# A change to a kernel

A Trainium2 kernel in Tile for eight cores. Each change is traced through the code before it is run; then its result is given, and at the end why.

## The inputs

From the reference program:

~~~python
kernel_name = 'mk_metaformer_d1_conv_nchw512_42a2f5'
~~~

The reference program's inputs, by name, type and shape, before any split over the cores:

~~~text
x: bfloat16 [16, 512, 32, 32]
L0_conv_w_qkv: bfloat16 [1536, 512]
L0_conv_w_proj: bfloat16 [512, 512]
L0_conv_b_proj: bfloat16 [512]
L0_ffn_fc1_w: bfloat16 [2048, 512]
L0_ffn_fc1_b: bfloat16 [2048]
L0_ffn_fc2_w: bfloat16 [256, 2048]
L0_ffn_fc2_b: bfloat16 [256]
~~~

## The kernel

This version passes the check below.

~~~python
from contextlib import ExitStack
import numpy as np
import concourse.bass as bass
from concourse import mybir
from concourse.libnrt import ArmIdentity, get_dma_mask_from_physical
from concourse.masks import make_identity
F32 = mybir.dt.float32
BF = mybir.dt.bfloat16
AF = mybir.ActivationFunctionType
OP = mybir.AluOpType
AX = mybir.AxisListType
ENG = mybir.EngineType
CORES = ("core_a", "core_b", "hbm")
C = 512
N = 1024
NCH = 2
CT = N // NCH
CF = CT // 2
def input_shard_spec():
    return {
        "x": (CORES, None, None, None),
        "L0_conv_w_proj": (CORES, None),
        "L0_ffn_fc1_w": (CORES, None),
        "L0_ffn_fc2_w": (None, CORES),
    }
def _interp_tables():
    pos = np.linspace(0.0, 1.0, C, dtype=np.float32) * np.float32(C // 2 - 1)
    i0 = np.clip(np.floor(pos).astype(np.int32), 0, C // 2 - 2)
    w = (pos - i0).astype(np.float32)
    wa = w.copy()
    wb = (1.0 - w).astype(np.float32)
    wa[0], wb[0] = 1.0, 0.0
    wa[C - 1], wb[C - 1] = 0.0, 1.0
    return np.broadcast_to(np.stack([wa, wb])[None], (128, 2, C)).copy()
def kernel(tc, ins, outs):
    nc = tc.nc
    out = outs[0].rearrange("b (p k) h w -> b p k (h w)", k=4)
    oth = outs[0].rearrange("(r b) (p k) h w -> b p r k (h w)", b=2, k=4)
    xin = ins["x"].rearrange("b (p k) h w -> b p k (h w)", k=4)
    groups = [list(range(8))]
    phys = {ArmIdentity(i, n=128).logical: ArmIdentity(i, n=128).pa for i in range(128)}
    tabs = nc.inline_tensor(_interp_tables(), name="interp_tab")
    stage = nc.dram_tensor("stage", [NCH, 2, 128, 7, 2 * CT], BF)
    with (
        tc.sbuf_pool(name="const", bufs=1) as cp,
        tc.sbuf_pool(name="big", bufs=1) as bp,
        tc.sbuf_pool(name="work", bufs=2) as wp,
        tc.psum_pool(name="pa", bufs=4) as pa,
        tc.psum_pool(name="pk", bufs=2) as pk,
    ):
        bstack = ExitStack()
        sp = bstack.enter_context(tc.sbuf_pool(name="startup", bufs=1))
        wn = sp.tile([128, 12, C], BF, name="wn")
        wq = ins["L0_conv_w_qkv"].rearrange("(t p) c -> p t c", p=128)
        xt = [bp.tile([128, 4, N], BF, name=f"xt{b}") for b in range(2)]
        nc.sync.dma_start(out=wn[:, 0:4], in_=wq[:, 0:4])
        nc.scalar.dma_start(out=xt[0][:, :, 0:512], in_=xin[0][:, :, 0:512])
        nc.sync.dma_start(out=wn[:, 8:12], in_=wq[:, 8:12])
        nc.scalar.dma_start(out=xt[0][:, :, 512:1024], in_=xin[0][:, :, 512:1024])
        f1n = sp.tile([128, 2, C], BF, name="f1n")
        nc.sync.dma_start(out=f1n[:], in_=ins["L0_ffn_fc1_w"].rearrange("(t p) c -> p t c", p=128))
        tab = sp.tile([128, 2, C], F32, name="tab")
        nc.sync.dma_start(out=tab[:], in_=tabs[:])
        nc.sync.dma_start(out=wn[:, 4:8], in_=wq[:, 4:8])
        f2n = sp.tile([128, 2, 256], BF, name="f2n")
        nc.sync.dma_start(out=f2n[:], in_=ins["L0_ffn_fc2_w"].rearrange("(p m) h -> p m h", m=2))
        pjn = sp.tile([64, C], BF, name="pjn")
        nc.sync.dma_start(out=pjn[:], in_=ins["L0_conv_w_proj"][:, :])
        bpj = cp.tile([128, 4], BF, name="bpj")
        nc.sync.dma_start(out=bpj[:], in_=ins["L0_conv_b_proj"].rearrange("(p k) -> p k", k=4))
        b1n = cp.tile([16, 128], BF, name="b1n")
        nc.sync.dma_start(out=b1n[:], in_=ins["L0_ffn_fc1_b"].rearrange("(m p) -> m p", p=128))
        b2n = cp.tile([128, 2], BF, name="b2n")
        nc.sync.dma_start(out=b2n[:], in_=ins["L0_ffn_fc2_b"].rearrange("(p m) -> p m", m=2))
        nc.sync.dma_start(out=xt[1][:], in_=xin[1])
        ident = cp.tile([128, 128], BF, name="ident")
        make_identity(nc, ident[:])
        ones = cp.tile([128, 128], BF, name="ones")
        nc.gpsimd.memset(ones[:], 1.0)
        ones32 = cp.tile([128, 128], F32, name="ones32")
        nc.gpsimd.memset(ones32[:], 1.0)
        scr = cp.tile([128, 2], F32, name="scr")
        mhalf = cp.tile([128, 8], F32, name="mhalf")
        nc.gpsimd.memset(mhalf[:], -0.5)
        bd = [cp.tile([128, 4, 128], BF, name=f"bd{b}") for b in range(2)]
        for b in range(2):
            nc.gpsimd.memset(bd[b][:], 0.0)
        wT = cp.tile([128, 4, 3 * C], BF, name="wT")
        rs = cp.tile([128, 12], F32, name="rs")
        def wsum(t, eng):
            if eng is nc.vector:
                rm = wp.tile([128, 1], F32, name="rm")
                nc.vector.tensor_reduce(rm[:], wn[:, t], AX.X, OP.add)
                nc.vector.tensor_scalar(rs[:, t:t + 1], rm[:], 1.0 / C, None, OP.mult)
            else:
                junk = sp.tile([128, C], BF, name="junk", bufs=2)
                nc.scalar.activation(junk[:], wn[:, t], AF.Copy, scale=1.0 / C, accum_out=rs[:, t:t + 1])
        def wsub(t):
            nc.vector.tensor_scalar(wn[:, t], wn[:, t], rs[:, t:t + 1], None, OP.subtract)
        def wtr(g):
            pt = pa.tile([128, 4, 2, 128], BF, name="a")
            for j in range(2):
                for k in range(4):
                    nc.tensor.transpose(pt[:, k, j], wn[:, 2 * g + j, k::4], ident[:])
            dst = wT[:, :, 256 * g:256 * g + 256]
            src = pt[:].rearrange("p k j d -> p k (j d)")
            if g in (0, 4):
                nc.vector.tensor_copy(dst, src)
            else:
                nc.scalar.copy(dst, src)
        mine = sp.tile([128, 1280], BF, name="mine")
        every = cp.tile([128, 8, 1280], BF, name="every")
        pm = cp.tile([128, 128], BF, name="pm")
        qid = cp.tile([128, 128], BF, name="qid")
        b1 = cp.tile([128, 16], F32, name="b1")
        b2 = cp.tile([128, 2], F32, name="b2")
        bp32 = cp.tile([128, 4], F32, name="bp32")
        def shared_prep():
            fA = sp.tile([128, 2, C + 2], F32, name="fA")
            fB = sp.tile([128, 2, C + 2], F32, name="fB")
            w1 = sp.tile([128, 2, 256], F32, name="w1")
            nc.gpsimd.memset(fA[:, :, 0:1], 0.0)
            nc.gpsimd.memset(fB[:, :, C:C + 1], 0.0)
            for t in range(2):
                nc.gpsimd.tensor_tensor(fA[:, t, 1:C + 1], f1n[:, t], tab[:, 0], OP.mult)
                nc.gpsimd.tensor_tensor(fB[:, t, 0:C], f1n[:, t], tab[:, 1], OP.mult)
            return fA, fB, w1
        def shared_adds(fA, fB, w1, i):
            if i == 0:
                nc.gpsimd.tensor_tensor(w1[:], fA[:, :, 0:C:2], fA[:, :, 1:C:2], OP.add)
            if i == 1:
                nc.gpsimd.tensor_tensor(w1[:], w1[:], fB[:, :, 1:C:2], OP.add)
            if i == 2:
                nc.gpsimd.tensor_tensor(w1[:], w1[:], fB[:, :, 2:C + 2:2], OP.add)
        def shared_prep2(fA, fB, w1):
            w1b = sp.tile([128, 2, 256], BF, name="w1b")
            f1s = sp.tile([128, 2], F32, name="f1s")
            nc.vector.tensor_reduce(f1s[:], w1[:], AX.X, OP.add)
            f1m = sp.tile([128, 2], F32, name="f1m")
            nc.vector.tensor_scalar(f1m[:], f1s[:], 1.0 / 256, None, OP.mult)
            for t in range(2):
                nc.vector.tensor_scalar(w1b[:, t], w1[:, t], f1m[:, t:t + 1], 0.5, OP.subtract, OP.mult)
            return w1b
        def shared_gather(w1b):
            pw = pa.tile([128, 1024], BF, name="a")
            for t in range(2):
                for j in range(2):
                    o = (t * 2 + j) * 128
                    nc.tensor.transpose(pw[:, o:o + 128], w1b[:, t, j::2], ident[:])
                    nc.tensor.transpose(pw[:, 512 + o:512 + o + 128], f2n[:, j, 128 * t:128 * t + 128], ident[:])
            nc.vector.tensor_copy(mine[:, 0:512], pw[:, 0:512])
            nc.vector.tensor_scalar(mine[:, 512:1024], pw[:, 512:1024], 0.5, None, OP.mult)
            pw2 = pa.tile([128, 4, 64], BF, name="a")
            for k in range(4):
                nc.tensor.transpose(pw2[:, k], pjn[:, 128 * k:128 * k + 128], ident[0:64, 0:64])
            nc.vector.tensor_copy(mine[:, 1024:1280], pw2[:].rearrange("p k o -> p (k o)"))
            with tc.collective(replica_groups=groups, shared_outs=[every[:]], sems=1) as cc:
                inc = cc.remote_dma_broadcast_einops(every[:], mine[:], remote_sem=cc.sems[0], repeat="R p f -> S p R f")
                cc.wait_inc(cc.sems[0], inc, acquire=[every[:]])
        def consts():
            pb = pa.tile([128, 16], BF, name="a")
            nc.tensor.transpose(pb[:], b1n[:], ident[0:16, 0:16])
            nc.vector.tensor_copy(b1[:], pb[:])
            nc.vector.tensor_scalar(b2[:], b2n[:], 0.5, None, OP.mult)
            nc.vector.tensor_copy(bp32[:], bpj[:])
            iv = ident[:].rearrange("p (f t) -> p f t", t=2)
            pv = pm[:].rearrange("p (f t) -> p f t", t=2)
            nc.vector.tensor_tensor(pv[:, :, 0:1], iv[:, :, 0:1], iv[:, :, 1:2], OP.subtract)
            nc.vector.tensor_tensor(pv[:, :, 1:2], iv[:, :, 1:2], iv[:, :, 0:1], OP.subtract)
            nc.vector.tensor_scalar(pm[:], pm[:], 0.5, None, OP.mult)
            nc.vector.tensor_scalar(qid[:], ident[:], -0.25, None, OP.mult)
        def w1T(h, j):
            o = ((h % 2) * 2 + j) * 128
            return every[:, h // 2, o:o + 128]
        def w2T(h, m):
            o = 512 + ((h % 2) * 2 + m) * 128
            return every[:, h // 2, o:o + 128]
        def pjT(pair):
            return every[:, :, 1024 + 64 * pair:1024 + 64 * pair + 64]
        def rsqrt_small(st, eps, tag):
            mv = wp.tile([128, 2, 4], F32, name=f"mv{tag}")
            nc.vector.tensor_scalar(mv[:], st[:], 1.0 / C, None, OP.mult)
            var = wp.tile([128, 4], F32, name=f"var{tag}")
            nc.vector.tensor_tensor(var[:], mv[:, 0], mv[:, 0], OP.mult)
            nc.vector.tensor_tensor(var[:], mv[:, 1], var[:], OP.subtract)
            nc.vector.tensor_scalar(var[:], var[:], 0.0, eps, OP.max, OP.add)
            r = wp.tile([128, 4], F32, name=f"r{tag}", bufs=4)
            nc.gpsimd.tensor_tensor(r[:], var[:], mhalf[:, 0:4], OP.pow)
            return r, mv
        r1 = {}
        xrt = {}
        sq1, rbs1, std = {}, {}, {}
        def SQ(b, i, ks_=(0, 2)):
            s = slice(512 * i, 512 * i + 512)
            if 0 in ks_:
                sq1[b, i] = wp.tile([128, 4, 512], BF, name="sq", bufs=2)
            sq = sq1[b, i]
            for k in ks_:
                if b == 0 and k == 2:
                    nc.vector.tensor_tensor(sq[:, 2:4], xt[b][:, 2:4, s], xt[b][:, 2:4, s], OP.mult)
                else:
                    nc.scalar.activation(sq[:, k:k + 2], xt[b][:, k:k + 2, s], AF.Square)
        def ST(b, i):
            sq = sq1[b, i]
            st = pa.tile([128, 2, 4], F32, name="a")
            for t in range(4):
                for k in range(4):
                    nc.tensor.matmul(st[:, 0, t:t + 1], lhsT=xt[b][:, k, 512 * i + 128 * t:512 * i + 128 * t + 128],
                                     rhs=ones[:, 0:1], start=k == 0, stop=k == 3)
            for t in range(4):
                for k in range(4):
                    nc.tensor.matmul(st[:, 1, t:t + 1], lhsT=sq[:, k, 128 * t:128 * t + 128],
                                     rhs=ones[:, 0:1], start=k == 0, stop=k == 3)
            std[b, i] = st
        def ST2(b, i):
            r1[b, i], _ = rsqrt_small(std[b, i], 1e-6, "a")
        def RBdg(b, i, eng):
            r = r1[b, i]
            if b == 0:
                dg = wp.tile([128, 4, 128], F32, name="dg", bufs=1)
                for t in range(4):
                    eng.tensor_scalar(dg[:, t], ident[:], r[:, t:t + 1], None, OP.mult)
            else:
                dg = wp.tile([128, 2, 4, 128], BF, name="dg", bufs=1)
                rh = wp.tile([128, 4], BF, name="rh", bufs=1)
                r2 = wp.tile([128, 2, 4], F32, name="r2", bufs=1)
                eng.tensor_copy(rh[:], r[:])
                eng.tensor_copy(r2[:, 0], rh[:])
                eng.tensor_tensor(r2[:, 1], r[:], r2[:, 0], OP.subtract)
                for q in range(2):
                    for t in range(4):
                        eng.tensor_scalar(dg[:, q, t], ident[:], r2[:, q, t:t + 1], None, OP.mult)
            rbs1[b, i] = dg
        def RB(b, i):
            dg = rbs1[b, i]
            pbt = pa.tile([128, 512], F32, name="a")
            if b == 0:
                nc.tensor.matmul(pbt[:], lhsT=ones32[:], rhs=dg[:].rearrange("p t n -> p (t n)"), start=True, stop=True)
            else:
                for q in range(2):
                    nc.tensor.matmul(pbt[:], lhsT=ones[:], rhs=dg[:, q].rearrange("p t n -> p (t n)"), start=q == 0, stop=q == 1)
            if i == 0:
                xrt[b] = bp.tile([128, 4, N], BF, name="xr")
            rbs = wp.tile([128, 512], F32, name="rbs")
            nc.scalar.copy(rbs[:], pbt[:])
            rbs1[b, i] = rbs
        def XR(b, i, k, eng):
            s = slice(512 * i, 512 * i + 512)
            eng.tensor_tensor(xrt[b][:, k, s], xt[b][:, k, s], rbs1[b, i][:], OP.mult)
        qe, vs, ke, ks, qsd, vtd, we = {}, {}, {}, {}, {}, {}, {}
        qpd, vpd, smd = {}, {}, {}
        def Tp(b, t):
            x = xt[b]
            if t == 0:
                qe[b] = bp.tile([128, 8, 512], BF, name="qe")
                vs[b] = bp.tile([128, 8, 512], BF, name="vs")
            xs = [x[:, k, 128 * t:128 * t + 128] for k in range(4)]
            qp = pa.tile([128, 8, 64], F32, name="a")
            for k in range(4):
                nc.tensor.matmul(qp[:].rearrange("p h c -> p (h c)"), lhsT=xs[k], rhs=wT[:, k, 0:512], start=k == 0, stop=k == 3)
            vp = pa.tile([128, 512], F32, name="a")
            for k in range(4):
                nc.tensor.matmul(vp[:], lhsT=xs[k], rhs=wT[:, k, 1024:1536], start=k == 0, stop=k == 3)
            qpd[b, t], vpd[b, t] = qp, vp
        def Td(b, t):
            qp = qpd[b, t]
            mx = wp.tile([128, 8], F32, name="mx")
            nc.vector.tensor_reduce(mx[:], qp[:], AX.X, OP.max)
            qs = wp.tile([128, 8, 64], F32, name="qs", bufs=4)
            nc.vector.tensor_tensor(qs[:], qp[:], mx[:].unsqueeze(2).to_broadcast([128, 8, 64]), OP.subtract)
            qsd[b, t] = qs
        def Ta(b, t):
            nc.scalar.activation(vs[b][:, t], vpd[b, t][:], AF.Copy, scale=r1[b, t // 4][:, t % 4:t % 4 + 1])
        def Ex(b, t):
            nc.scalar.activation(qe[b][:, t], qsd[b, t][:].rearrange("p h c -> p (h c)"), AF.Exp, scale=r1[b, t // 4][:, t % 4:t % 4 + 1])
        def Sm(b, t):
            sm = wp.tile([128, 8], F32, name="sm_", bufs=4)
            nc.vector.tensor_reduce(sm[:], qe[b][:, t].rearrange("p (h c) -> p h c", h=8), AX.X, OP.add)
            nc.vector.reciprocal(sm[:], sm[:])
            vh = vs[b][:, t].rearrange("p (h c) -> p h c", h=8)
            nc.gpsimd.tensor_tensor(vh, vh, sm[:].unsqueeze(2).to_broadcast([128, 8, 64]), OP.mult)
        def T(b, t, ex=True):
            Tp(b, t)
            if ex and t:
                Ex(b, t - 1)
            Td(b, t)
            Ta(b, t)
            if ex and t:
                Sm(b, t - 1)
        kpd = {}
        def Kp(b, m, hs=(0, 1)):
            if m == 0 and 0 in hs:
                ke[b] = bp.tile([128, 4, N], BF, name="ke")
                ks[b] = wp.tile([128, 4], F32, name="ks")
            if 0 in hs:
                kpd[b, m] = pk.tile([128, N], F32, name="k")
            kp = kpd[b, m]
            for i in hs:
                for k in range(4):
                    nc.tensor.matmul(kp[:, 512 * i:512 * i + 512], lhsT=wT[:, k, 512 + 128 * m:640 + 128 * m],
                                     rhs=xrt[b][:, k, 512 * i:512 * i + 512], start=k == 0, stop=k == 3)
        def Kd(b, m):
            kp = kpd[b, m]
            km = wp.tile([128, 1], F32, name="km")
            nc.vector.tensor_reduce(km[:], kp[:], AX.X, OP.max, negate=True)
            nc.scalar.activation(ke[b][:, m], kp[:], AF.Exp, bias=km[:], accum_out=ks[b][:, m:m + 1])
        def K(b, m):
            Kp(b, m)
            Kd(b, m)
        def QV(b):
            for g in range(2):
                qv = pa.tile([128, 2, 128], F32, name="a")
                ms = slice(2 * g, 2 * g + 2)
                for i in range(2):
                    w = slice(128 * (2 * g + i), 128 * (2 * g + i) + 128)
                    for t in range(8):
                        nc.tensor.matmul(qv[:, i], lhsT=qe[b][:, t, w], rhs=vs[b][:, t, w], start=t == 0, stop=t == 7)
                nc.vector.tensor_copy(bd[b][0:64, ms, 0:64], qv[0:64, :, 0:64])
                nc.vector.tensor_copy(bd[b][64:128, ms, 64:128], qv[64:128, :, 64:128])
        rkd = {}
        def WE(b, ms=range(4)):
            if 0 in ms:
                rkd[b] = wp.tile([128, 4], F32, name="rk")
                nc.vector.reciprocal(rkd[b][:], ks[b][:])
                we[b] = wp.tile([128, 4, 4, 128], BF, name="we", bufs=1)
            rk = rkd[b]
            for m in ms:
                wep = pa.tile([128, 8, 64], F32, name="a")
                nc.tensor.matmul(wep[:], lhsT=bd[b][:, m], rhs=pjT(m), start=True, stop=True)
                src = wep[:].rearrange("d r o -> d (r o)").rearrange("d (p m) -> d m p", m=4)
                if m % 2:
                    nc.scalar.activation(we[b][:, m], src, AF.Copy, scale=rk[:, m:m + 1])
                else:
                    nc.vector.tensor_scalar(we[b][:, m], src, rk[:, m:m + 1], None, OP.mult)
        s2d, sqd, r2d, mrd, lld, based, ecd, rpd = {}, {}, {}, {}, {}, {}, {}, {}
        def Y(b, ch, mts, q=True):
            n0 = ch * CT
            tt = xt[b][:, :, n0:n0 + CT]
            if 0 in mts:
                sqd[b, ch] = wp.tile([128, 4, CT], BF, name="sq", bufs=2)
                s2d[b, ch] = wp.tile([128, 2, CT], BF, name="s2")
            sq, s2 = sqd[b, ch], s2d[b, ch]
            for mt in mts:
                yp = pa.tile([128, CT], F32, name="a")
                for m in range(4):
                    nc.tensor.matmul(yp[:], lhsT=we[b][:, m, mt], rhs=ke[b][:, m, n0:n0 + CT], start=m == 0, stop=m == 3)
                nc.vector.scalar_tensor_tensor(tt[:, mt], yp[:], bp32[:, mt:mt + 1], tt[:, mt], OP.add, OP.add)
                if q:
                    Yq(b, ch, (mt,))
                if mt % 2:
                    nc.vector.tensor_tensor(s2[:, mt // 2], tt[:, mt - 1], tt[:, mt], OP.add)
        def Yq(b, ch, mts):
            for mt in mts:
                nc.scalar.activation(sqd[b, ch][:, mt], xt[b][:, mt, ch * CT:ch * CT + CT], AF.Square)
        def S(b, ch):
            s2, sq = s2d[b, ch], sqd[b, ch]
            st = pa.tile([128, 2, 4], F32, name="a")
            for t in range(4):
                for k in range(2):
                    nc.tensor.matmul(st[:, 0, t:t + 1], lhsT=s2[:, k, 128 * t:128 * t + 128], rhs=ones[:, 0:1], start=k == 0, stop=k == 1)
            for t in range(4):
                for k in range(4):
                    nc.tensor.matmul(st[:, 1, t:t + 1], lhsT=sq[:, k, 128 * t:128 * t + 128], rhs=ones[:, 0:1], start=k == 0, stop=k == 3)
            r2d[b, ch] = rsqrt_small(st, 1e-5, "b")
        def gelu_table():
            nc.scalar.activation(scr[:, 0:1], mhalf[:, 0:1], AF.Gelu)
        def exp_table():
            nc.scalar.activation(scr[:, 1:2], mhalf[:, 0:1], AF.Exp)
        def S2(b, ch):
            r2, mv2 = r2d[b, ch]
            mr = wp.tile([128, 4], F32, name="mr")
            nc.vector.tensor_tensor(mr[:], mv2[:, 0], r2[:], OP.mult)
            dr = wp.tile([128, 4, 128], BF, name="dr", bufs=2)
            dm = wp.tile([128, 4, 128], BF, name="dm", bufs=2)
            for t in range(4):
                nc.vector.tensor_scalar(dr[:, t], ident[:], r2[:, t:t + 1], None, OP.mult)
            for t in range(4):
                nc.vector.tensor_scalar(dm[:, t], pm[:], mr[:, t:t + 1], None, OP.mult)
            r2d[b, ch] = (dr, dm)
        def B(b, ch):
            n0 = ch * CT
            tt = xt[b][:, :, n0:n0 + CT]
            dr, dm = r2d[b, ch]
            s2 = s2d[b, ch]
            if (b, ch) == (0, 0):
                bt = pk.tile([128, 2, CT], F32, name="k")
                rp, mp = bt[:, 0], bt[:, 1]
            else:
                rp = pa.tile([128, CT], F32, name="a")[:]
                mp = pa.tile([128, CT], F32, name="a")[:]
            nc.tensor.matmul(rp, lhsT=ones[:], rhs=dr[:].rearrange("p t n -> p (t n)"), start=True, stop=True)
            nc.tensor.matmul(mp, lhsT=ones[:], rhs=dm[:].rearrange("p t n -> p (t n)"), start=True, stop=True)
            for j in range(2):
                nc.vector.tensor_tensor(s2[:, j], s2[:, j], rp, OP.mult)
            ll = wp.tile([128, 2, CF], BF, name="ll")
            nc.vector.tensor_tensor(ll[:], s2[:, :, 0::2], s2[:, :, 1::2], OP.add)
            lld[b, ch], rpd[b, ch] = ll, (rp, mp)
        r1d = {}
        def Bc(b, ch, dve=False):
            rp, mp = rpd[b, ch]
            r1b = wp.tile([128, CT], BF, name="r1b")
            md = wp.tile([128, CT], BF, name="md")
            if dve:
                nc.vector.tensor_scalar(r1b[:], rp, 1.0, None, OP.add)
                nc.vector.tensor_copy(md[:], mp)
            else:
                nc.scalar.activation(r1b[:], rp, AF.Copy, bias=1.0)
                nc.scalar.copy(md[:], mp)
            r1d[b, ch], mrd[b, ch] = r1b, md
        def Bb(b, ch):
            tt = xt[b][:, :, ch * CT:ch * CT + CT]
            base = wp.tile([128, 2, 4, CF], BF, name="base")
            r1v = r1d[b, ch][:].rearrange("p (s n) -> p s n", s=2)
            for k in range(4):
                nc.gpsimd.tensor_tensor(base[:, :, k], tt[:, k].rearrange("p (s n) -> p s n", s=2), r1v, OP.mult)
            based[b, ch] = base
        htd, fod = {}, {}
        HF = CF // 2
        HTB = 2
        def cols(sub):
            return slice(0, CF) if sub is None else slice(HF * sub, HF * sub + HF)
        LAG = 3
        pend = []
        def fc2():
            b, ch, h, sub, cs_ = pend.pop(0)
            fo, fs = fod[b, ch, sub], cs_
            for m in range(2):
                if h == 0:
                    nc.tensor.matmul(fo[:, m, fs], lhsT=qid[:], rhs=lld[b, ch][:, m, cs_], start=True, stop=False)
                nc.tensor.matmul(fo[:, m, fs], lhsT=w2T(h, m), rhs=htd[b, ch][:, h, cs_], start=False, stop=h == 15)
        def F(b, ch, hs=range(16), sub=None):
            cs_ = cols(sub)
            ll = lld[b, ch]
            for h in hs:
                if h == 0:
                    if not sub:
                        htd[b, ch] = wp.tile([128, 16, CF], BF, name="ht", bufs=HTB)
                    fod[b, ch, sub] = pk.tile([128, 2, 512], F32, name="k")
                hp = pa.tile([128, cs_.stop - cs_.start], F32, name="a")
                for j in range(2):
                    nc.tensor.matmul(hp[:], lhsT=w1T(h, j), rhs=ll[:, j, cs_], start=j == 0, stop=j == 1)
                nc.scalar.activation(htd[b, ch][:, h, cs_], hp[:], AF.Gelu, bias=b1[:, h:h + 1])
                pend.append((b, ch, h, sub, cs_))
                if len(pend) > LAG:
                    fc2()
        def flush():
            while pend:
                fc2()
        def Ra(b, ch, sub=None, js=(0, 1)):
            md, fo = mrd[b, ch], fod[b, ch, sub]
            if not sub and 0 in js:
                ed[b, ch] = wp.tile([128, 2, 2, CF], BF, name="e", bufs=1)
            e = ed[b, ch]
            for s in range(2) if sub is None else (sub,):
                for j in js:
                    nc.vector.scalar_tensor_tensor(
                        e[:, s, j].rearrange("p (f t) -> p f t", t=2),
                        fo[:, j, HF * s:HF * s + HF].unsqueeze(2).to_broadcast([128, HF, 2]), b2[:, j:j + 1],
                        md[:, CF * s:CF * s + CF].rearrange("p (f t) -> p f t", t=2), OP.add, OP.subtract)
        def Rb(b, ch, sub=None, js=(0, 1)):
            e, base = ed[b, ch], based[b, ch]
            for s in range(2) if sub is None else (sub,):
                js_ = slice(js[0], js[-1] + 1)
                bs = base[:, s].rearrange("p (j k) n -> p j k n", j=2)[:, js_]
                nc.vector.tensor_tensor(bs, bs, e[:, s, js_].unsqueeze(2).to_broadcast([128, len(js), 2, CF]), OP.add)
        def R(b, ch, sub=None):
            if sub is None:
                Ra(b, ch)
                Rb(b, ch)
            else:
                for j in range(2):
                    Ra(b, ch, sub, (j,))
                    Rb(b, ch, sub, (j,))
        ed = {}
        def D(b, ch, s):
            n0 = ch * CT + s * CF
            res = based[b, ch]
            parts = ((0, 4),) if b == 0 else ((0, 2), (2, 4))
            sems = cs.sems[2 * ch + s:2 * ch + s + 1] if b == 0 else cs.sems[4 + 4 * ch + 2 * s:6 + 4 * ch + 2 * s]
            for arm in tc.SwitchCoreId([ENG.Pool, ENG.SP], n=128):
                rank = arm.logical % 8
                dst = phys[arm.logical - rank]
                def mask(k):
                    return get_dma_mask_from_physical(phys[arm.logical - rank + k].phys, dst.phys)
                def land(j):
                    return stage[ch][s] if b == 0 else stg[:, ch, s, j]
                if rank:
                    for j, (k0, k1) in enumerate(parts):
                        cs.remote_dma(land(j)[:, rank - 1], res[:, s, k0:k1].rearrange("p k n -> p (k n)"), remote_sem=sems[j],
                                      pid=dst.pnc, routing_id=dst.rid, dma_engine_mask=mask(rank))
                else:
                    nc.sync.dma_start(out=out[b, :, :, n0:n0 + CF], in_=res[:, s])
                    if (b, ch, s) == (0, 0, 0):
                        cs.wait_entry_barrier(synchronizes=[stage[:], stg[:]])
                    for j, (k0, k1) in enumerate(parts):
                        cs.wait_inc(sems[j], sum(bin(mask(k)).count("1") for k in range(1, 8)), acquire=[land(j)])
                        for k in range(k0, k1):
                            nc.sync.dma_start(out=oth[b][:, 1:8, k, n0:n0 + CF], in_=land(j)[:, :, CF * (k - k0):CF * (k - k0) + CF])
        v, g, A = nc.vector, nc.gpsimd, nc.scalar
        with tc.manual_schedule(engines={ENG.PE, ENG.Activation, ENG.DVE, ENG.Pool}):
            wsum(0, A)
            wsum(2, v)
            wsum(1, A)
            wsum(3, A)
            wsub(0)
            wsub(1)
            wsub(2)
            wsub(3)
            SQ(0, 0)
            wtr(0)
            wsum(9, A)
            wtr(1)
            ST(0, 0)
            wsum(11, A)
            wsum(8, v)
            wsub(8)
            wsum(10, v)
            wsub(9)
            wsub(10)
            wsub(11)
            ST2(0, 0)
            wtr(4)
            wtr(5)
            SQ(0, 1)
            T(0, 0)
            RBdg(0, 0, v)
            fw = shared_prep()
            Tp(0, 1)
            wsum(4, A)
            Ex(0, 0)
            ST(0, 1)
            Td(0, 1)
            Ta(0, 1)
            Sm(0, 0)
            ST2(0, 1)
            wsum(5, A)
            T(0, 2)
            shared_adds(*fw, 0)
            RB(0, 0)
            wsub(4)
            wsub(5)
            wsum(6, A)
            T(0, 3)
            wtr(2)
            wsum(7, A)
            RBdg(0, 1, v)
            XR(0, 0, 0, v)
            XR(0, 0, 1, v)
            XR(0, 0, 2, g)
            XR(0, 0, 3, g)
            T(0, 4)
            shared_adds(*fw, 1)
            wsub(6)
            wsub(7)
            RB(0, 1)
            SQ(1, 0, (0,))
            XR(0, 1, 2, g)
            XR(0, 1, 3, g)
            T(0, 5)
            shared_adds(*fw, 2)
            wtr(3)
            XR(0, 1, 0, v)
            XR(0, 1, 1, v)
            SQ(1, 0, (2,))
            T(0, 6)
            SQ(1, 1, (0,))
            K(0, 0)
            w1b = shared_prep2(*fw)
            T(0, 7)
            SQ(1, 1, (2,))
            ST(1, 0)
            Ex(0, 7)
            K(0, 1)
            shared_gather(w1b)
            bstack.close()
            stg = bstack.enter_context(tc.sbuf_pool(name="stgp", bufs=1)).tile([128, NCH, 2, 2, 7, CT], BF, name="stg")
            ST2(1, 0)
            Sm(0, 7)
            K(0, 2)
            ST(1, 1)
            K(0, 3)
            ST2(1, 1)
            consts()
            RBdg(1, 0, g)
            QV(0)
            T(1, 0)
            WE(0)
            Y(0, 0, (0, 1))
            RB(1, 0)
            RBdg(1, 1, g)
            T(1, 1)
            Y(0, 0, (2, 3))
            T(1, 2)
            RB(1, 1)
            S(0, 0)
            for k in range(2):
                XR(1, 0, k, g)
            T(1, 3)
            S2(0, 0)
            Tp(1, 4)
            Ex(1, 3)
            gelu_table()
            B(0, 0)
            Td(1, 4)
            Ta(1, 4)
            Bc(0, 0)
            Tp(1, 5)
            Sm(1, 3)
            Td(1, 5)
            Ta(1, 5)
            Bb(0, 0)
            with tc.collective(replica_groups=groups, shared_outs=[stage[:], stg[:]], sems=6 * NCH) as cs:
                F(0, 0, hs=range(0, 3))
                Y(0, 1, (0, 1))
                F(0, 0, hs=range(3, 6))
                Y(0, 1, (2, 3))
                F(0, 0, hs=range(6, 10))
                S(0, 1)
                for k in range(2, 4):
                    XR(1, 0, k, g)
                T(1, 6, ex=False)
                F(0, 0, hs=range(10, 12))
                S2(0, 1)
                F(0, 0, hs=range(12, 14))
                B(0, 1)
                for k in range(4):
                    XR(1, 1, k, g)
                F(0, 0, hs=range(14, 16))
                T(1, 7, ex=False)
                Bc(0, 1)
                F(0, 1, hs=range(0, 6), sub=0)
                R(0, 0)
                D(0, 0, 0)
                Bb(0, 1)
                F(0, 1, hs=range(6, 16), sub=0)
                exp_table()
                Ex(1, 4)
                Ex(1, 5)
                Kp(1, 0, (0,))
                flush()
                Ra(0, 1, 0)
                Kp(1, 0, (1,))
                Ex(1, 6)
                Kp(1, 1)
                Kd(1, 0)
                Ex(1, 7)
                Sm(1, 4)
                Kp(1, 2)
                Kd(1, 1)
                Sm(1, 5)
                Sm(1, 6)
                Sm(1, 7)
                D(0, 0, 1)
                Kp(1, 3)
                Kd(1, 2)
                Kd(1, 3)
                QV(1)
                WE(1)
                gelu_table()
                Y(1, 0, (0, 1))
                Rb(0, 1, 0)
                D(0, 1, 0)
                Y(1, 0, (2, 3))
                F(0, 1, hs=range(0, 8), sub=1)
                S(1, 0)
                Y(1, 1, (0,), q=False)
                F(0, 1, hs=range(8, 11), sub=1)
                Yq(1, 1, (0,))
                F(0, 1, hs=range(11, 16), sub=1)
                S2(1, 0)
                B(1, 0)
                Y(1, 1, (1,), q=False)
                flush()
                Bc(1, 0)
                Yq(1, 1, (1,))
                Y(1, 1, (2,), q=False)
                F(1, 0, hs=range(0, 3), sub=0)
                Ra(0, 1, 1)
                Rb(0, 1, 1)
                D(0, 1, 1)
                Bb(1, 0)
                Yq(1, 1, (2,))
                F(1, 0, hs=range(3, 7), sub=0)
                Y(1, 1, (3,), q=False)
                F(1, 0, hs=range(7, 11), sub=0)
                Yq(1, 1, (3,))
                F(1, 0, hs=range(11, 15), sub=0)
                S(1, 1)
                F(1, 0, hs=range(15, 16), sub=0)
                F(1, 0, hs=range(0, 4), sub=1)
                R(1, 0, 0)
                D(1, 0, 0)
                S2(1, 1)
                F(1, 0, hs=range(4, 11), sub=1)
                B(1, 1)
                F(1, 0, hs=range(11, 14), sub=1)
                Bc(1, 1, dve=True)
                Bb(1, 1)
                F(1, 0, hs=range(14, 16), sub=1)
                F(1, 1, hs=range(0, 4), sub=0)
                R(1, 0, 1)
                D(1, 0, 1)
                F(1, 1, hs=range(4, 16), sub=0)
                F(1, 1, hs=range(0, 4), sub=1)
                R(1, 1, 0)
                D(1, 1, 0)
                F(1, 1, hs=range(4, 16), sub=1)
                flush()
                R(1, 1, 1)
                D(1, 1, 1)
        bstack.close()
~~~

## The check

Each version is built for the chip and then run in the instruction-level simulator with its race detector on. The run must end, and the outputs must be finite and agree with the reference within bounds. A version can fail by a data race, a semaphore race, a deadlock, NaN or inf, wrong values, a read of memory that it has not written, or a refusal by the build. The simulator fills memory that was never written with NaN and refuses most reads of bytes that still belong to an earlier tile. Tile gives a tile its slot at its first write; tiles of one tag take their slots in the order in which the code first writes them, while other ready work may be reordered; a deadlock over slots is found when the kernel is built.

## Change 1, to the kernel above

~~~diff
--- before.py
+++ after.py
@@ -177,15 +177,17 @@
             return every[:, h // 2, o:o + 128]
         def pjT(pair):
             return every[:, :, 1024 + 64 * pair:1024 + 64 * pair + 64]
-        def rsqrt_small(st, eps, tag):
-            mv = wp.tile([128, 2, 4], F32, name=f"mv{tag}")
-            nc.vector.tensor_scalar(mv[:], st[:], 1.0 / C, None, OP.mult)
+        def rsqrt_small(st, eps, tag, mean=False):
             var = wp.tile([128, 4], F32, name=f"var{tag}")
-            nc.vector.tensor_tensor(var[:], mv[:, 0], mv[:, 0], OP.mult)
-            nc.vector.tensor_tensor(var[:], mv[:, 1], var[:], OP.subtract)
+            nc.vector.scalar_tensor_tensor(var[:], st[:, 0], -1.0 / (C * C), st[:, 0], OP.mult, OP.mult)
+            nc.vector.scalar_tensor_tensor(var[:], st[:, 1], 1.0 / C, var[:], OP.mult, OP.add)
             nc.vector.tensor_scalar(var[:], var[:], 0.0, eps, OP.max, OP.add)
             r = wp.tile([128, 4], F32, name=f"r{tag}", bufs=4)
             nc.gpsimd.tensor_tensor(r[:], var[:], mhalf[:, 0:4], OP.pow)
+            mv = None
+            if mean:
+                mv = wp.tile([128, 4], F32, name=f"mv{tag}")
+                nc.vector.tensor_scalar(mv[:], st[:, 0], 1.0 / C, None, OP.mult)
             return r, mv
         r1 = {}
         xrt = {}
@@ -361,52 +363,55 @@
             for t in range(4):
                 for k in range(4):
                     nc.tensor.matmul(st[:, 1, t:t + 1], lhsT=sq[:, k, 128 * t:128 * t + 128], rhs=ones[:, 0:1], start=k == 0, stop=k == 3)
-            r2d[b, ch] = rsqrt_small(st, 1e-5, "b")
+            r2d[b, ch] = rsqrt_small(st, 1e-5, "b", mean=True)
         def gelu_table():
             nc.scalar.activation(scr[:, 0:1], mhalf[:, 0:1], AF.Gelu)
         def exp_table():
             nc.scalar.activation(scr[:, 1:2], mhalf[:, 0:1], AF.Exp)
+        drd, dmd = {}, {}
         def S2(b, ch):
             r2, mv2 = r2d[b, ch]
-            mr = wp.tile([128, 4], F32, name="mr")
-            nc.vector.tensor_tensor(mr[:], mv2[:, 0], r2[:], OP.mult)
             dr = wp.tile([128, 4, 128], BF, name="dr", bufs=2)
-            dm = wp.tile([128, 4, 128], BF, name="dm", bufs=2)
             for t in range(4):
                 nc.vector.tensor_scalar(dr[:, t], ident[:], r2[:, t:t + 1], None, OP.mult)
-            for t in range(4):
-                nc.vector.tensor_scalar(dm[:, t], pm[:], mr[:, t:t + 1], None, OP.mult)
-            r2d[b, ch] = (dr, dm)
+            drd[b, ch] = dr
         def B(b, ch):
-            n0 = ch * CT
-            tt = xt[b][:, :, n0:n0 + CT]
-            dr, dm = r2d[b, ch]
             s2 = s2d[b, ch]
             if (b, ch) == (0, 0):
                 bt = pk.tile([128, 2, CT], F32, name="k")
                 rp, mp = bt[:, 0], bt[:, 1]
             else:
-                rp = pa.tile([128, CT], F32, name="a")[:]
-                mp = pa.tile([128, CT], F32, name="a")[:]
-            nc.tensor.matmul(rp, lhsT=ones[:], rhs=dr[:].rearrange("p t n -> p (t n)"), start=True, stop=True)
-            nc.tensor.matmul(mp, lhsT=ones[:], rhs=dm[:].rearrange("p t n -> p (t n)"), start=True, stop=True)
+                rp, mp = pa.tile([128, CT], F32, name="a")[:], None
+            nc.tensor.matmul(rp, lhsT=ones[:], rhs=drd[b, ch][:].rearrange("p t n -> p (t n)"), start=True, stop=True)
             for j in range(2):
                 nc.vector.tensor_tensor(s2[:, j], s2[:, j], rp, OP.mult)
             ll = wp.tile([128, 2, CF], BF, name="ll")
             nc.vector.tensor_tensor(ll[:], s2[:, :, 0::2], s2[:, :, 1::2], OP.add)
             lld[b, ch], rpd[b, ch] = ll, (rp, mp)
+        def Bd(b, ch):
+            r2, mv2 = r2d[b, ch]
+            mr = wp.tile([128, 4], F32, name="mr")
+            nc.vector.tensor_tensor(mr[:], mv2[:], r2[:], OP.mult)
+            dm = wp.tile([128, 4, 128], BF, name="dm", bufs=1)
+            for t in range(4):
+                nc.vector.tensor_scalar(dm[:, t], pm[:], mr[:, t:t + 1], None, OP.mult)
+            rp, mp = rpd[b, ch]
+            if mp is None:
+                mp = pa.tile([128, CT], F32, name="a")[:]
+            nc.tensor.matmul(mp, lhsT=ones[:], rhs=dm[:].rearrange("p t n -> p (t n)"), start=True, stop=True)
+            rpd[b, ch] = rp, mp
         r1d = {}
         def Bc(b, ch, dve=False):
-            rp, mp = rpd[b, ch]
             r1b = wp.tile([128, CT], BF, name="r1b")
+            if dve:
+                nc.vector.tensor_scalar(r1b[:], rpd[b, ch][0], 1.0, None, OP.add)
+            else:
+                nc.scalar.activation(r1b[:], rpd[b, ch][0], AF.Copy, bias=1.0)
+            r1d[b, ch] = r1b
+        def Bm(b, ch, dve=False):
             md = wp.tile([128, CT], BF, name="md")
-            if dve:
-                nc.vector.tensor_scalar(r1b[:], rp, 1.0, None, OP.add)
-                nc.vector.tensor_copy(md[:], mp)
-            else:
-                nc.scalar.activation(r1b[:], rp, AF.Copy, bias=1.0)
-                nc.scalar.copy(md[:], mp)
-            r1d[b, ch], mrd[b, ch] = r1b, md
+            (nc.vector.tensor_copy if dve else nc.scalar.copy)(md[:], rpd[b, ch][1])
+            mrd[b, ch] = md
         def Bb(b, ch):
             tt = xt[b][:, :, ch * CT:ch * CT + CT]
             base = wp.tile([128, 2, 4, CF], BF, name="base")
@@ -457,12 +462,12 @@
                         e[:, s, j].rearrange("p (f t) -> p f t", t=2),
                         fo[:, j, HF * s:HF * s + HF].unsqueeze(2).to_broadcast([128, HF, 2]), b2[:, j:j + 1],
                         md[:, CF * s:CF * s + CF].rearrange("p (f t) -> p f t", t=2), OP.add, OP.subtract)
-        def Rb(b, ch, sub=None, js=(0, 1)):
+        def Rb(b, ch, sub=None, js=(0, 1), eng=nc.vector):
             e, base = ed[b, ch], based[b, ch]
             for s in range(2) if sub is None else (sub,):
                 js_ = slice(js[0], js[-1] + 1)
                 bs = base[:, s].rearrange("p (j k) n -> p j k n", j=2)[:, js_]
-                nc.vector.tensor_tensor(bs, bs, e[:, s, js_].unsqueeze(2).to_broadcast([128, len(js), 2, CF]), OP.add)
+                eng.tensor_tensor(bs, bs, e[:, s, js_].unsqueeze(2).to_broadcast([128, len(js), 2, CF]), OP.add)
         def R(b, ch, sub=None):
             if sub is None:
                 Ra(b, ch)
@@ -604,7 +609,9 @@
             Td(1, 4)
             Ta(1, 4)
             Bc(0, 0)
+            Bd(0, 0)
             Tp(1, 5)
+            Bm(0, 0)
             Sm(1, 3)
             Td(1, 5)
             Ta(1, 5)
@@ -619,14 +626,16 @@
                 for k in range(2, 4):
                     XR(1, 0, k, g)
                 T(1, 6, ex=False)
-                F(0, 0, hs=range(10, 12))
                 S2(0, 1)
-                F(0, 0, hs=range(12, 14))
+                F(0, 0, hs=range(10, 13))
                 B(0, 1)
                 for k in range(4):
                     XR(1, 1, k, g)
+                F(0, 0, hs=range(13, 14))
+                Bd(0, 1)
                 F(0, 0, hs=range(14, 16))
                 T(1, 7, ex=False)
+                Bm(0, 1)
                 Bc(0, 1)
                 F(0, 1, hs=range(0, 6), sub=0)
                 R(0, 0)
@@ -660,41 +669,50 @@
                 Y(1, 0, (0, 1))
                 Rb(0, 1, 0)
                 D(0, 1, 0)
-                Y(1, 0, (2, 3))
-                F(0, 1, hs=range(0, 8), sub=1)
+                F(0, 1, hs=range(0, 3), sub=1)
+                Y(1, 0, (2, 3), q=False)
+                F(0, 1, hs=range(3, 5), sub=1)
+                Yq(1, 0, (2,))
+                F(0, 1, hs=range(5, 7), sub=1)
+                Yq(1, 0, (3,))
+                F(0, 1, hs=range(7, 11), sub=1)
                 S(1, 0)
+                F(0, 1, hs=range(11, 16), sub=1)
+                flush()
+                S2(1, 0)
                 Y(1, 1, (0,), q=False)
-                F(0, 1, hs=range(8, 11), sub=1)
+                Ra(0, 1, 1)
+                Rb(0, 1, 1, eng=g)
+                D(0, 1, 1)
                 Yq(1, 1, (0,))
-                F(0, 1, hs=range(11, 16), sub=1)
-                S2(1, 0)
                 B(1, 0)
                 Y(1, 1, (1,), q=False)
-                flush()
                 Bc(1, 0)
+                Bb(1, 0)
                 Yq(1, 1, (1,))
                 Y(1, 1, (2,), q=False)
-                F(1, 0, hs=range(0, 3), sub=0)
-                Ra(0, 1, 1)
-                Rb(0, 1, 1)
-                D(0, 1, 1)
-                Bb(1, 0)
+                F(1, 0, hs=range(0, 2), sub=0)
+                Bd(1, 0)
+                F(1, 0, hs=range(2, 5), sub=0)
                 Yq(1, 1, (2,))
-                F(1, 0, hs=range(3, 7), sub=0)
+                Bm(1, 0, dve=True)
                 Y(1, 1, (3,), q=False)
-                F(1, 0, hs=range(7, 11), sub=0)
+                F(1, 0, hs=range(5, 9), sub=0)
                 Yq(1, 1, (3,))
-                F(1, 0, hs=range(11, 15), sub=0)
+                F(1, 0, hs=range(9, 13), sub=0)
                 S(1, 1)
-                F(1, 0, hs=range(15, 16), sub=0)
+                F(1, 0, hs=range(13, 16), sub=0)
                 F(1, 0, hs=range(0, 4), sub=1)
                 R(1, 0, 0)
                 D(1, 0, 0)
                 S2(1, 1)
-                F(1, 0, hs=range(4, 11), sub=1)
+                F(1, 0, hs=range(4, 9), sub=1)
                 B(1, 1)
+                F(1, 0, hs=range(9, 11), sub=1)
+                Bd(1, 1)
                 F(1, 0, hs=range(11, 14), sub=1)
                 Bc(1, 1, dve=True)
+                Bm(1, 1, dve=True)
                 Bb(1, 1)
                 F(1, 0, hs=range(14, 16), sub=1)
                 F(1, 1, hs=range(0, 4), sub=0)
~~~

### Trace

1. Hunks in order.
 - `rsqrt_small`: drops the copy of `st` into `mv`. Two `scalar_tensor_tensor` ops read `st` (pool `pa`, PSUM) directly, and `mv` becomes an optional [128, 4] tile.
 - `S`: passes `mean=True`. `S2` builds only `dr`. `B` writes only `rp`. New `Bd` builds `mr` and `dm` (now `bufs=1`) and the matmul into `mp`. `Bc` is split into `Bc` (`r1b`) and `Bm` (`md`).
 - `Rb`: gains an `eng` argument.
 - Schedule: `Bd` and `Bm` are inserted for all four (b, ch); `F`, `Y`, `Yq`, `S`, `Ra`, `Rb`, `D` and `Bb` move around (1, 0).

2. The new variance algebra. With `st[:, 0]` = sum and `st[:, 1]` = sum of squares, the first op gives sum·(-1/C²)·sum = -mean². The second gives sumsq/C + var, which is E[x²] - mean². The clamp and eps are unchanged, so the formula is right. `var` is written by the first op before the second reads it as its SBUF operand.

3. Are those operands legal? The line is `nc.vector.scalar_tensor_tensor(var[:], st[:, 0], -1.0 / (C * C), st[:, 0], OP.mult, OP.mult)`. Here `st` comes from `pa.tile([128, 2, 4], F32, name="a")`, and `pa` is a `tc.psum_pool`. Both tensor inputs are therefore PSUM, and the scalar is an immediate. The Trainium skill's PSUM page states that a VectorE instruction may take at most one tensor input from PSUM; given two, the chip reads the second as zeros and raises no error. The exempt cases are pointer scalars and the match-value pairs, and this instruction is neither. Naming the same tensor twice is not an exemption.
 The old code read `st` once, into `mv` in SBUF, and squared `mv[:, 0]` there. The second new op pairs `st[:, 1]` with `var` in SBUF and is legal. The `mv` op has one PSUM input. The first op breaks the rule on every call, beginning with `ST2(0, 0)`.

4. What follows from step 3? If a builder check covers the rule, the build refuses. If zeros are read, `var` becomes -0 and then E[x²], so the result lacks mean². For inputs with a small mean over 512 channels that is a tiny relative shift, which a bound may tolerate. If the second read is modelled as ordinary data, values are right. The printed code does not show which, so the remaining places still matter.

5. `pa` slots for (0, 1). First writes run: rp, hp13, mp, hp14, hp15, then qp and vp of `T(1, 7)`. rp is held until `Bc(0, 1)` and mp until `Bm(0, 1)`, both on ScalarE after `Ta(1, 7)`. Two of four slots remain. hp14 and hp15 are freed by their Gelus, which come earlier in the ScalarE order and need nothing later; qp and vp then fit. `Td` frees qp and `Ta` frees vp. No cycle appears.

6. `pa` slots for (1, 0) and (1, 1). At (1, 0), rp is freed by `Bc(1, 0)` before `Bd(1, 0)` takes mp. Then hp2 to hp4 share three slots, and `Bm(1, 0, dve=True)` follows the `dm` ops on VectorE. At (1, 1), rp and mp are held across `F` 11 to 13, leaving two slots recycled by Gelus. The VectorE ops before `Bc(1, 1)` include `R(1, 0, 0)`. Its `fo` needs fc2 of h=15: after sub 0, `pend` holds 13, 14 and 15, and pushing sub 1's h = 0, 1, 2 pops exactly these. It ends in time.

7. `bt` at (0, 0): `[128, 2, 512]` F32, so rp and mp lie in separate 2 KiB banks. `Bc` may read rp while `Bd` writes mp without a shared bank. `Bm(0, 0)` on ScalarE waits for PE's mp, which waits for `dm`, issued on VectorE after `Td(1, 4)`, whose qp is already written. `bt` frees before later `k` tiles need it.

8. `pk` order late: fod(0,1,1), fod(1,0,0), fod(1,0,1). The third needs the first released by `Ra(0, 1, 1)`, which now stands right after `flush()`. That flush pops h = 13 to 15 of sub 1, so `fo` is complete at the read.

9. Is each renamed value present at its reader? `drd` is set in `S2` before `B`; `rpd` in `B` before `Bd` and `Bc`; the tuple is replaced in `Bd` before every `Bm`; `mrd` is set in `Bm` before each `Ra`. At (0, 1) `Bm` precedes `Ra(0, 1, 0)`, and at (1, 0) it precedes `R(1, 0, 0)`. `ST2` discards the None.

10. SBUF rotation. `mvb` has two slots, and `S(1, 0)` reuses the one last read in `Bd(0, 0)`. `dm` with one slot is rewritten only after its PE read, far earlier. `md(1, 0)` reuses (0, 0)'s slot after `R(0, 0)`; `md(1, 1)` reuses (0, 1)'s after `Ra(0, 1, 1)`. `sq` for (1, 1) first needs `S(0, 1)` done, and it is. Space shrinks.

11. `Rb(0, 1, 1, eng=g)`: `base` and `e` are both SBUF, so GpSimd may read them. `Ra` on VectorE precedes it through a tracked dependency, and `D(0, 1, 1)` follows it. The next `e` tile, one slot, waits for this Pool read; Pool needs nothing from `R(1, 0, 0)` to reach it.

12. `S(1, 0)` reads `sq` squares 0 to 3: `Y(1, 0, (0, 1))` squares 0 and 1, and the two `Yq` calls supply 2 and 3 before it. `B(1, 0)` scales `s2` only after `S` has read it.

13. Weighing: slots, names, moved reads and order all close. The one fault is the doubled PSUM input in `rsqrt_small`, certain on every schedule and met at the first call. The most likely result is refusal by the build as an illegal operand pair. A pass remains open if no check covers it, since dropping mean² shifts values little; wrong values are the lesser third case.

Verdict before the run: the build refuses it (chance of passing: 39 in 100).

### Result

The version was refused by the build.

~~~text
AssertionError: scalar_tensor_tensor: in0 and in1 cannot both be in PSUM; an instruction reads at most one non-scalar input from PSUM (copy one to SBUF first)
~~~

## Trying a fix

Step 3 already found this fault: in0 and in1 of the message are the two `st[:, 0]` operands of the first `scalar_tensor_tensor` in `rsqrt_small`. The repair puts one factor, the mean, in SBUF. No other printed operation pairs two PSUM tensors.

~~~diff
--- before.py
+++ after.py
@@ -178,15 +178,13 @@
         def pjT(pair):
             return every[:, :, 1024 + 64 * pair:1024 + 64 * pair + 64]
-        def rsqrt_small(st, eps, tag, mean=False):
+        def rsqrt_small(st, eps, tag):
+            mv = wp.tile([128, 4], F32, name=f"mv{tag}")
+            nc.vector.tensor_scalar(mv[:], st[:, 0], 1.0 / C, None, OP.mult)
             var = wp.tile([128, 4], F32, name=f"var{tag}")
-            nc.vector.scalar_tensor_tensor(var[:], st[:, 0], -1.0 / (C * C), st[:, 0], OP.mult, OP.mult)
+            nc.vector.scalar_tensor_tensor(var[:], st[:, 0], -1.0 / C, mv[:], OP.mult, OP.mult)
             nc.vector.scalar_tensor_tensor(var[:], st[:, 1], 1.0 / C, var[:], OP.mult, OP.add)
             nc.vector.tensor_scalar(var[:], var[:], 0.0, eps, OP.max, OP.add)
             r = wp.tile([128, 4], F32, name=f"r{tag}", bufs=4)
             nc.gpsimd.tensor_tensor(r[:], var[:], mhalf[:, 0:4], OP.pow)
-            mv = None
-            if mean:
-                mv = wp.tile([128, 4], F32, name=f"mv{tag}")
-                nc.vector.tensor_scalar(mv[:], st[:, 0], 1.0 / C, None, OP.mult)
             return r, mv
         r1 = {}
@@ -364,5 +362,5 @@
                 for k in range(4):
                     nc.tensor.matmul(st[:, 1, t:t + 1], lhsT=sq[:, k, 128 * t:128 * t + 128], rhs=ones[:, 0:1], start=k == 0, stop=k == 3)
-            r2d[b, ch] = rsqrt_small(st, 1e-5, "b", mean=True)
+            r2d[b, ch] = rsqrt_small(st, 1e-5, "b")
         def gelu_table():
             nc.scalar.activation(scr[:, 0:1], mhalf[:, 0:1], AF.Gelu)
~~~

The mean now reaches SBUF first, so each operation reads PSUM once, and sum · (-1/C) · mean is still -mean². `mva` returns with two slots of [128, 4] F32, half the width of the first kernel's tile. `mvb` is reused only after the matching `Bd`. The remaining risk is a second fault behind the refusal, in the moved `Bd`, `Bm` or Pool `Rb`; the slot counts speak against one. Chance of passing: 87 in 100.

The patched version passed the check.

The run confirms that the one build fault is gone and that the moved `Bd`, `Bm` and Pool `Rb` pass the check with it; no run tested those hunks alone, and the patched version was not run on a chip. The patch cures the fault. It gives up the optional `mean`: `mv` is made in the `ST2` calls too, as [128, 4], and the variance again waits for that tile.

## Why change 1 failed

The rule is the one in the message, and the Trainium skill's PSUM page gives the same limit: a VectorE instruction takes at most one tensor input from PSUM. One tensor named twice counts as two. Before the change, `mv` was filled in SBUF from `st`, and the square was `mv[:, 0]` times `mv[:, 0]`, so no operation there read PSUM through two inputs.

On a chip. The build refuses this version, so no program exists and nothing reaches a chip.

The trace in hindsight. Step 3 decided it. Step 4 left open, as a guess about the builder, whether the build refuses, zeros are read or ordinary data is read; the result settles that the build refuses.

Step 8 is false in "which now stands right after `flush()`": `S2(1, 0)` and `Y(1, 1, (0,), q=False)` stand between `flush()` and `Ra(0, 1, 1)`. Its conclusion holds, since `flush()` still precedes the read and pops h = 13 to 15.

The trace named no second fault, and the patched version showed none in the check.

To carry over. When a change removes an SBUF copy of a PSUM tile and lets a VectorE operation read the tile directly, count the tensor inputs in PSUM, and count one tensor used as both in0 and in1 as two.
